# A change to a kernel

A Trainium2 kernel in Tile for eight cores. Each change is traced through the code before it is run; then its result is given, and at the end why.

## The reference

~~~python
import numpy as np
import jax
import jax.numpy as jnp
def _softmax(x, axis=-1):
    return jax.nn.softmax(x, axis=axis)
def _gelu(x):
    return jax.nn.gelu(x, approximate=True)
def _silu(x):
    return jax.nn.silu(x)
def _sigmoid(x):
    return jax.nn.sigmoid(x)
def _layernorm(x, axis=-1, eps=1e-05):
    m = jnp.mean(x, axis=axis, keepdims=True)
    v = jnp.var(x, axis=axis, keepdims=True)
    return (x - m) / jnp.sqrt(v + eps)
def _scatter_add(tgt, idx, src, axis=0):
    return tgt.at[idx].add(src)
def _segment_sum(src, seg, n):
    return jax.ops.segment_sum(src, seg, n)
kernel_name = 'mk_adaln_d1_jaxref_r8_395dfc'
def setup_float32(seed: int=0):
    np.random.seed(seed)
    _w = jnp.asarray
    def _L0_attn_setup():
        import jax, jax.numpy as jnp
        import numpy as np
        HEADS = 16
        KV_HEADS = 4
        DIM_HEAD = 64
        SCALE = DIM_HEAD ** (-0.5)
        def _rotate_half(x):
            x1, x2 = jnp.split(x, 2, axis=-1)
            return jnp.concatenate((-x2, x1), axis=-1)
        def _rope_freqs(n, d):
            inv_freq = 1.0 / 10000.0 ** (jnp.arange(0, d, 2, dtype=jnp.float32) / d)
            freqs = jnp.einsum('i,j->ij', jnp.arange(n, dtype=jnp.float32), inv_freq)
            return jnp.concatenate((freqs, freqs), axis=-1)
        key = jax.random.key(0)
        ks = jax.random.split(key, 4)
        b, n, dim = (2, 256, 128)
        inner = HEADS * DIM_HEAD
        s = dim ** (-0.5)
        return {'x': jax.random.normal(ks[0], (b, n, dim), jnp.float32), 'Wq': jax.random.normal(ks[1], (dim, inner), jnp.float32) * s, 'Wkv': jax.random.normal(ks[2], (dim, DIM_HEAD * KV_HEADS * 2), jnp.float32) * s, 'Wo': jax.random.normal(ks[3], (inner, dim), jnp.float32) * s, 'bo': jnp.zeros((dim,), jnp.float32)}
    _L0_attn_in = _L0_attn_setup()
    def _L0_ffn_setup():
        import jax, jax.numpy as jnp
        import numpy as np
        def _binarize(w):
            alpha = jax.lax.stop_gradient(jnp.mean(jnp.abs(w), axis=1, keepdims=True))
            bw = alpha * jnp.sign(w)
            return w + jax.lax.stop_gradient(bw - w)
        key = jax.random.key(0)
        k1, k2, k3, k4, k5 = jax.random.split(key, 5)
        D, H = (128, 512)
        x = jax.random.normal(k1, (64, 196, D), dtype=jnp.float32)
        w1 = jax.random.normal(k2, (H, D), dtype=jnp.float32) * 0.02
        b1 = jax.random.normal(k3, (H,), dtype=jnp.float32) * 0.02
        w2 = jax.random.normal(k4, (D, H), dtype=jnp.float32) * 0.02
        b2 = jax.random.normal(k5, (D,), dtype=jnp.float32) * 0.02
        return {'x': x, 'w1': w1, 'b1': b1, 'w2': w2, 'b2': b2}
    _L0_ffn_in = _L0_ffn_setup()
    _L0_c = _w((lambda *s: np.random.randn(*s).astype(np.float32) * 0.05)(16, 128))
    _L0_wmod = _w((lambda *s: np.random.randn(*s).astype(np.float32) * 0.05)(128, 6 * 128) * 128 ** (-0.5))
    _d = {'L0_attn_x': _L0_attn_in['x'], 'L0_attn_Wq': _L0_attn_in['Wq'], 'L0_attn_Wkv': _L0_attn_in['Wkv'], 'L0_attn_Wo': _L0_attn_in['Wo'], 'L0_attn_bo': _L0_attn_in['bo'], 'L0_ffn_w1': _L0_ffn_in['w1'], 'L0_ffn_b1': _L0_ffn_in['b1'], 'L0_ffn_w2': _L0_ffn_in['w2'], 'L0_ffn_b2': _L0_ffn_in['b2'], 'L0_c': _L0_c, 'L0_wmod': _L0_wmod}
    _x0 = _d['L0_attn_x']
    _d['L0_attn_x'] = jax.random.normal(jax.random.fold_in(jax.random.key(0), 1), (16, 256, 128), dtype=_x0.dtype)
    del _x0
    return _d
def reference_float32(L0_attn_x, L0_attn_Wq, L0_attn_Wkv, L0_attn_Wo, L0_attn_bo, L0_ffn_w1, L0_ffn_b1, L0_ffn_w2, L0_ffn_b2, L0_c, L0_wmod):
    def _L0_attn_ref(x, Wq, Wkv, Wo, bo):
        import jax, jax.numpy as jnp
        import numpy as np
        HEADS = 16
        KV_HEADS = 4
        DIM_HEAD = 64
        SCALE = DIM_HEAD ** (-0.5)
        def _rotate_half(x):
            x1, x2 = jnp.split(x, 2, axis=-1)
            return jnp.concatenate((-x2, x1), axis=-1)
        def _rope_freqs(n, d):
            inv_freq = 1.0 / 10000.0 ** (jnp.arange(0, d, 2, dtype=jnp.float32) / d)
            freqs = jnp.einsum('i,j->ij', jnp.arange(n, dtype=jnp.float32), inv_freq)
            return jnp.concatenate((freqs, freqs), axis=-1)
        b, n, dim = x.shape
        g = HEADS // KV_HEADS
        q = (x @ Wq).reshape(b, n, HEADS, DIM_HEAD).transpose(0, 2, 1, 3)
        kv = (x @ Wkv).reshape(b, n, 2 * KV_HEADS, DIM_HEAD)
        k = kv[:, :, :KV_HEADS].transpose(0, 2, 1, 3)
        v = kv[:, :, KV_HEADS:].transpose(0, 2, 1, 3)
        freqs = _rope_freqs(n, DIM_HEAD)
        cos, sin = (jnp.cos(freqs), jnp.sin(freqs))
        q = q * cos + _rotate_half(q) * sin
        k = k * cos + _rotate_half(k) * sin
        k = jnp.repeat(k, g, axis=1)
        v = jnp.repeat(v, g, axis=1)
        dots = jnp.einsum('bhid,bhjd->bhij', q, k) * SCALE
        attn = jax.nn.softmax(dots, axis=-1)
        out = jnp.einsum('bhij,bhjd->bhid', attn, v)
        out = out.transpose(0, 2, 1, 3).reshape(b, n, HEADS * DIM_HEAD)
        return out @ Wo + bo
    def _L0_ffn_ref(x, w1, b1, w2, b2):
        import jax, jax.numpy as jnp
        import numpy as np
        def _binarize(w):
            alpha = jax.lax.stop_gradient(jnp.mean(jnp.abs(w), axis=1, keepdims=True))
            bw = alpha * jnp.sign(w)
            return w + jax.lax.stop_gradient(bw - w)
        bw1 = _binarize(w1)
        h = jnp.einsum('bsd,hd->bsh', x, bw1) + b1
        h = jax.nn.gelu(h, approximate=False)
        bw2 = _binarize(w2)
        out = jnp.einsum('bsh,dh->bsd', h, bw2) + b2
        return out
    x = L0_attn_x
    mod = (_silu(L0_c) @ L0_wmod).reshape(L0_c.shape[0], 6, 1, -1)
    sa, ca, ga, sb, cb, gb = (mod[:, 0], mod[:, 1], mod[:, 2], mod[:, 3], mod[:, 4], mod[:, 5])
    ga = (2 * (ga >= 0) - 1) * jnp.maximum(jnp.abs(ga), 0.25)
    gb = (2 * (gb >= 0) - 1) * jnp.maximum(jnp.abs(gb), 0.25)
    h = _layernorm(x, axis=-1) * (1 + ca) + sa
    x = x + ga * _L0_attn_ref(h, L0_attn_Wq, L0_attn_Wkv, L0_attn_Wo, L0_attn_bo)
    h = _layernorm(x, axis=-1) * (1 + cb) + sb
    x = x + gb * _L0_ffn_ref(h, L0_ffn_w1, L0_ffn_b1, L0_ffn_w2, L0_ffn_b2)
    return x
_drawn_inputs = setup_float32
def setup_float32(seed=0):
    import zlib
    import numpy as np
    out = dict(_drawn_inputs(seed))
    spreads = {'L0_attn_bo': (0.0, 0.325)}
    factors = {'L0_ffn_w1': 6.708, 'L0_ffn_b1': 8.0, 'L0_ffn_w2': 6.502, 'L0_ffn_b2': 8.0}
    for name, (base, spread) in spreads.items():
        noise = np.random.default_rng([zlib.crc32(name.encode()), seed]).standard_normal(out[name].shape)
        drawn = base * np.exp(spread * noise) if base else spread * noise
        out[name] = jnp.asarray(drawn.astype(out[name].dtype))
    for name, factor in factors.items():
        out[name] = (out[name] * factor).astype(out[name].dtype)
    return out
def setup_inputs():
    return {k: jnp.asarray(v).astype(jnp.bfloat16) for k, v in setup_float32(0).items()}
def reference(**inputs):
    out = reference_float32(**{k: v.astype(jnp.float32) for k, v in inputs.items()})
    return jax.tree.map(lambda v: v.astype(jnp.bfloat16), out)
~~~

## The kernel

This version passes the check below. Lines that stand in the diff are not repeated here, as marked.

~~~python
import numpy as np
import ml_dtypes
import concourse.bass as bass
import concourse.tile as tile
from concourse import mybir
from concourse.libnrt import (
    PhysicalAddress,
    get_dma_mask_from_physical,
    logical_to_physical_core_id,
)
AF = mybir.ActivationFunctionType
OP = mybir.AluOpType
BF = mybir.dt.bfloat16
F32 = mybir.dt.float32
AX = mybir.AxisListType
EPS = 1e-5
# ... lines 17 to 27 stand in the diff
    return {"L0_attn_x": (mesh, None, None), "L0_c": (mesh, None)}
def _consts():
    ident = np.eye(128, dtype=np.float32)
    fold = np.zeros((128, 128), np.float32)
    for m in range(128):
        d = m if m < 64 else (m - 64 + 32) % 64
        fold[d, m] = 1.0
        fold[64 + (d + 32) % 64, m] = 1.0
    freq = 1.0 / 10000.0 ** (np.arange(0, 64, 2, dtype=np.float32) / 64)
    pos = np.array([2 * p + c for c in range(2) for p in range(128)], np.float32)
    ang = np.concatenate([freq, freq])[:, None] * pos[None, :]
    sign = np.where(np.arange(64) < 32, 1.0, -1.0)[:, None]
    table = np.concatenate([np.cos(ang), sign * np.sin(ang)], 0)
    return np.concatenate([ident, fold, table], 1).astype(ml_dtypes.bfloat16)
def kernel(tc, ins, outs):
    nc = tc.nc
    x, cin = ins["L0_attn_x"], ins["L0_c"]
    wq, wkv, wo = ins["L0_attn_Wq"], ins["L0_attn_Wkv"], ins["L0_attn_Wo"]
    w1, w2 = ins["L0_ffn_w1"], ins["L0_ffn_w2"]
    out = outs[0]
    cdram = nc.inline_tensor(_consts(), name="adaln_consts")
# ... lines 49 to 58 stand in the diff
        xb = [T([128, 2, 128], BF, f"x{b}") for b in range(2)]
        con = T([128, 512], BF, "con")
        cT = T([128, 2], BF, "cT")
        wmods = T([128, 768], BF, "wmods")
        wqs = [T([128, 4, 2, 64], BF, f"wqs{g}") for g in range(4)]
        wks = T([128, 4, 2, 64], BF, "wks")
        wvs = T([128, 256], BF, "wvs")
        wos = T([128, 8, 128], BF, "wos")
        w1s = T([128, 4, 128], BF, "w1s")
        w2s = T([128, 512], BF, "w2s")
        vec = T([128, 2], BF, "vec")
        b1c = T([128, 4], BF, "b1c")
        ones = T([128, 256], BF, "ones")
        epst = T([128, 1], F32, "epst")
        mhalf = T([128, 2], F32, "mhalf")
        ident, fold, rope = con[:, 0:128], con[:, 128:256], con[:, 256:512]
        def load_wq(eng, g, d):
            eng.dma_start(out=wqs[g][:, :, d, :], in_=wq[:, g * 256:(g + 1) * 256].rearrange("k (h e) -> k h e", h=4))
        def load_wk(eng, d):
            eng.dma_start(out=wks[:, :, d, :], in_=wkv[:, 0:256].rearrange("k (h e) -> k h e", h=4))
        nc.scalar.preload_act_table_set("natural_log_exp_and_others")
        nc.sync.dma_start(out=xb[0][:], in_=x[0].rearrange("(p c) d -> p c d", c=2))
        nc.scalar.dma_start(out=cT[:], in_=cin.rearrange("b d -> d b"), allow_slow_non_contiguous=True)
        nc.sync.dma_start(out=wmods[:], in_=ins["L0_wmod"][:, :])
        nc.scalar.dma_start(out=con[:], in_=cdram[:, :])
        load_wk(nc.sync, 0)
        load_wk(nc.scalar, 1)
        load_wq(nc.sync, 0, 0)
        load_wq(nc.sync, 0, 1)
        nc.gpsimd.dma_start(out=wvs[:], in_=wkv[:, 256:512])
        nc.gpsimd.dma_start(out=xb[1][:], in_=x[1].rearrange("(p c) d -> p c d", c=2))
        nc.gpsimd.dma_start(out=w1s[:], in_=w1.rearrange("(p c) d -> p c d", c=4))
        nc.gpsimd.dma_start(out=w2s[:], in_=w2[:, :])
        for g in (1, 2, 3):
            for d in range(2):
                load_wq(nc.sync, g, d)
        nc.sync.dma_start(out=wos[:], in_=wo.rearrange("(c p) d -> p c d", p=128))
        nc.sync.dma_start(out=vec[:, 0:1], in_=ins["L0_attn_bo"].rearrange("(p o) -> p o", o=1), allow_slow_non_contiguous=True)
        nc.sync.dma_start(out=vec[:, 1:2], in_=ins["L0_ffn_b2"].rearrange("(p o) -> p o", o=1), allow_slow_non_contiguous=True)
        nc.sync.dma_start(out=b1c[:], in_=ins["L0_ffn_b1"].rearrange("(p c) -> p c", c=4))
        ex = T([128, 2], F32, "ex")
        sc = T([128, 2], BF, "sc")
        mod = T([128, 6, 2], F32, "mod")
        ca1 = T([128, 2], F32, "ca1")
        cb1 = T([128, 2], F32, "cb1")
        xn = [T([128, 2, 128], BF, f"xn{b}") for b in range(2)]
        hT = [T([128, 256], BF, f"hT{b}") for b in range(2)]
        gcl = T([128, 2, 2], F32, "gcl")
        gt = T([128, 2, 2], F32, "gt")
        bgt = T([128, 2, 2], F32, "bgt")
        dg = T([128, 2, 3, 128], BF, "dg")
        gabc = T([128, 2, 128], BF, "gabc")
        wog = [T([128, 8, 128], BF, f"wog{b}") for b in range(2)]
        al = T([128, 5], F32, "al")
        ag = T([128, 2], F32, "ag")
        junk = T([128, 512], BF, "junk")
        sg1 = T([128, 4, 128], BF, "sg1")
        sg2 = T([128, 512], BF, "sg2")
        w1T = T([128, 512], BF, "w1T")
        w2T = [T([128, 4, 128], BF, f"w2T{b}") for b in range(2)]
        lg = [T([128, 2], F32, f"lg{b}") for b in range(2)]
# ... lines 120 to 126 stand in the diff
        qs = T([128, 8, 2, 4, 128], BF, "qs")
        ob = T([128, 8, 2, 256], BF, "ob")
        oT = T([128, 8, 2, 2, 128], BF, "oT")
        rcs = T([128, 8, 2, 4], F32, "rcs")
        mv = [T([128, 2, 2], F32, f"mv{b}") for b in range(2)]
        st = [T([128, 2, 6], F32, f"st{b}") for b in range(2)]
        rs = [T([128, 2], F32, f"rs{b}") for b in range(2)]
        mvt = [T([128, 2], F32, f"mvt{j}") for j in range(4)]
        stt = [T([128, 6], F32, f"stt{j}") for j in range(4)]
        rst = [T([128, 1], F32, f"rst{j}") for j in range(4)]
        vet = [T([128, 1], F32, f"vet{j}") for j in range(4)]
        x1 = [T([128, 128], F32, f"x1{j}") for j in range(4)]
        h2 = [T([128, 128], BF, f"h2{j}") for j in range(4)]
        h2T = [T([128, 128], BF, f"h2T{j}") for j in range(4)]
# ... lines 141 to 149 stand in the diff
            else:
                nc.vector.tensor_copy(out=out, in_=in_)
        def op_stat(e, b):
            for c in range(2):
                nc.vector.bn_stats(out=st[b][:, c, :], in_=xb[b][:, c, :])
            for c in range(2):
                nc.vector.bn_aggr(out=mv[b][:, c, :], in_=st[b][:, c, :])
        def op_rs(e, b):
            nc.scalar.activation(out=lg[b][:], in_=mv[b][:, :, 1], func=AF.Ln, bias=epst[:, 0:1])
            nc.scalar.activation(out=rs[b][:], in_=lg[b][:], func=AF.Exp, scale=-0.5)
        def op_xn(e, b):
            eng = nc.gpsimd if e == "G" else nc.vector
# ... lines 162 to 168 stand in the diff
            nc.vector.tensor_scalar(out=hT[b][:], in0=ps.pop(("tx", b))[:], scalar1=ca1[:, b:b + 1], scalar2=mod[:, 0, b:b + 1], op0=OP.mult, op1=OP.add)
        def op_mex(e):
            nc.scalar.activation(out=ex[:], in_=cT[:], func=AF.Exp, scale=-1.0)
        def op_msl(e):
            nc.vector.tensor_scalar_add(out=ex[:], in0=ex[:], scalar1=1.0)
# ... lines 174 to 180 stand in the diff
            mps = ps.pop("mm")
# ... lines 182 to 200 stand in the diff
            copy(e, va[:, 4 * b:4 * b + 4, :, 0:64], ps.pop(("vp", b))[:].rearrange("p k (g d) -> p g k d", g=4))
        def rope4(qc):
# ... lines 203 to 209 stand in the diff
            nc.vector.tensor_mul(out=qs[:, bg, qc], in0=ps.pop(("q", bg, qc))[:], in1=rope4(qc))
        def op_ra(e, bg, qc):
            qa = ps["qa", bg, qc] = wrk.tile([128, 4, 128], BF, name="qa", tag="qa", bufs=4)
# ... lines 213 to 231 stand in the diff
            nc.vector.tensor_mul(
                out=ob[:, bg, qc].rearrange("p (h d) -> p h d", h=4),
                in0=ps.pop(("p", bg, qc))[:, :, 0:64], in1=rcs[:, bg, qc].unsqueeze(2).to_broadcast([128, 4, 64]))
        def op_na(e, bg, qc):
            oa = ps["oa", bg, qc] = wrk.tile([128, 4, 64], BF, name="oa", tag="oa", bufs=4)
            nc.scalar.copy(out=oa[:], in_=ps["p", bg, qc][:, :, 0:64])
        def op_ng(e, bg, qc):
            nc.gpsimd.tensor_mul(
# ... lines 240 to 250 stand in the diff
        def op_oc(e, bg, n, qc):
# ... lines 252 to 266 stand in the diff
            nc.vector.tensor_scalar_add(out=vet[ch][:], in0=mvt[ch][:, 1:2], scalar1=EPS)
        def op_xc(e, ch):
            copy(e, x1[ch][:], ps["w", ch][:])
        def op_pw(e, ch):
            nc.gpsimd.tensor_tensor(out=rst[ch][:], in0=vet[ch][:], in1=mhalf[:, 0:1], op=OP.pow)
        def op_h2(e, ch):
# ... lines 273 to 288 stand in the diff
                nc.tensor.matmul(out=ps["hp", ch][:, k, :], lhsT=w1T[:, k * 128:(k + 1) * 128], rhs=h2T[ch][:], start=False, stop=k == 3)
# ... lines 290 to 297 stand in the diff
                nc.tensor.matmul(out=ps["f", ch][:], lhsT=hg[ch][:, k, :], rhs=w2T[ch // 2][:, k, :], start=False, stop=k == 3)
        def op_fin(e, ch):
            nc.vector.tensor_add(out=fin[:, ch * 128:(ch + 1) * 128], in0=ps.pop(("f", ch))[:], in1=x1[ch][:])
        def op_ck(e):
            r = rcs[:].rearrange("p s q h -> p (s q h)")
# ... lines 303 to 313 stand in the diff
            for i, j in ((0, 2), (1, 5)):
                nc.gpsimd.tensor_scalar(out=gt[:, i, :], in0=mod[:, j, :], scalar1=0.0, scalar2=2.0, op0=OP.is_ge, op1=OP.mult)
            nc.gpsimd.tensor_scalar_add(out=gt[:], in0=gt[:], scalar1=-1.0)
            for i, j in ((0, 2), (1, 5)):
                nc.gpsimd.tensor_mul(out=gcl[:, i, :], in0=gt[:, i, :], in1=mod[:, j, :])
            nc.gpsimd.tensor_scalar_max(out=gcl[:], in0=gcl[:], scalar1=0.25)
            nc.gpsimd.tensor_mul(out=gcl[:], in0=gcl[:], in1=gt[:])
        def diag(j, b, col):
            nc.gpsimd.tensor_scalar(out=dg[:, b, j, :], in0=ident, scalar1=col, scalar2=0.0, op0=OP.mult, op1=OP.add)
        def op_dga(e):
# ... lines 324 to 330 stand in the diff
        def op_wog(e, b):
            nc.gpsimd.tensor_mul(out=wog[b][:], in0=wos[:], in1=gabc[:, b, :].unsqueeze(1).to_broadcast([128, 8, 128]))
        def op_bgd(e):
            for i in range(2):
                nc.gpsimd.tensor_scalar(out=bgt[:, i, :], in0=gcl[:, i, :], scalar1=vec[:, i:i + 1], scalar2=None, op0=OP.mult)
            for b in range(2):
                diag(1, b, bgt[:, 0, b:b + 1])
                diag(2, b, bgt[:, 1, b:b + 1])
        def op_ab1(e):
            if e == "A":
                for c in range(4):
                    nc.scalar.activation(out=junk[:, c * 128:(c + 1) * 128], in_=w1s[:, c, :], func=AF.Abs, accum_out=al[:, c:c + 1])
            else:
                nc.vector.tensor_reduce(out=al[:, 0:4], in_=w1s[:], axis=AX.X, op=OP.add, apply_absolute_value=True)
        def op_ab2(e):
            if e == "A":
                nc.scalar.activation(out=junk[:], in_=w2s[:], func=AF.Abs, accum_out=al[:, 4:5])
            else:
                nc.vector.tensor_reduce(out=al[:, 4:5], in_=w2s[:], axis=AX.X, op=OP.add, apply_absolute_value=True)
        def op_sg1(e):
            nc.scalar.sign(out=sg1[:], in_=w1s[:])
        def op_sg2(e):
            nc.scalar.sign(out=sg2[:], in_=w2s[:])
        def op_al(e):
            for c in range(4):
                nc.gpsimd.tensor_scalar(out=sg1[:, c, :], in0=sg1[:, c, :], scalar1=al[:, c:c + 1], scalar2=1.0 / 128, op0=OP.mult, op1=OP.mult)
        def op_ag(e):
            nc.gpsimd.tensor_scalar(out=ag[:], in0=gcl[:, 1, :], scalar1=al[:, 4:5], scalar2=1.0 / 512, op0=OP.mult, op1=OP.mult)
# ... lines 359 to 371 stand in the diff
            copy(e, w2T[b][:].rearrange("p c d -> p (c d)"), ps.pop(("tw2", b))[:])
        table = {}
        for b in range(2):
            for n, f in (("stat", op_stat), ("rs", op_rs), ("xn", op_xn), ("tx", op_tx), ("ht", op_ht), ("vp", op_vp), ("vc", op_vc),
# ... lines 376 to 382 stand in the diff
                         ("hb", op_hb), ("hp", op_hp), ("gl", op_gl), ("fb", op_fb), ("f", op_f), ("fin", op_fin)):
                table[f"{n}{ch}"] = (f, ch)
        for bg in range(8):
            for qc in range(2):
# ... lines 387 to 395 stand in the diff
        for k in range(8):
            table[f"fl{k}"] = (op_fl,)
        for n, f in (("mex", op_mex), ("msl", op_msl), ("mm", op_mm), ("mcp", op_mcp), ("tbl", op_tbl), ("ck", op_ck), ("bp", op_bp), ("bs", op_bs),
# ... lines 399 to 405 stand in the diff
            nc.vector.memset(ones[:], 1.0)
            nc.vector.memset(epst[:], EPS)
# ... lines 408 to 425 stand in the diff
                    nc.vector.tensor_reduce(out=mx[:], in_=sx[:], axis=AX.X, op=OP.max)
                    nc.vector.tensor_scalar_mul(out=mx[:], in0=mx[:], scalar1=-0.125)
# ... lines 428 to 440 stand in the diff
                    rx = wrk.tile([128, 2], F32, name="rx", tag="rx")
                    nc.vector.reciprocal(out=rx[:], in_=ox[:, :, 64])
# ... lines 443 to 458 stand in the diff
                op_xc("V", ch)
                op_pw("G", ch)
# ... lines 461 to 476 stand in the diff
                r = arm.logical % 8
                base = arm.logical - r
                src = int(arm) % 128
                dst = logical_to_physical_core_id(base, arm.node_id_4)
                if r == 0:
                    tot = 0
                    for q in range(1, 8):
                        s = logical_to_physical_core_id(base + q, arm.node_id_4)
                        tot += bin(get_dma_mask_from_physical(s, dst)).count("1")
                    cc.wait_entry_barrier(synchronizes=[land[:, 1:8, :]])
                    pairs = out.rearrange("(r b) (p c) d -> b p r (c d)", b=2, c=2)
                    nc.sync.dma_start(out=pairs[0][:, 0, :], in_=land[:, 0, 0:256])
                    cc.wait_inc(recv[0], tot, acquire=[land[:, 1:8, 0:256]])
                    nc.sync.dma_start(out=pairs[0][:, 1:8, :], in_=land[:, 1:8, 0:256])
                    cc.wait_inc(recv[1], 2 * tot, acquire=[land[:, 1:8, 256:512]])
                    nc.sync.dma_start(out=pairs[1], in_=land[:, :, 256:512])
                else:
                    pa = PhysicalAddress.from_phys(dst, node_id=arm.node_id_4)
                    mask = get_dma_mask_from_physical(src, dst)
                    for lo, hi, sem in ((0, 256, recv[0]), (256, 384, recv[1]), (384, 512, recv[1])):
                        cc.remote_dma(land[:, r, lo:hi], fin[:, lo:hi], remote_sem=sem, pid=pa.pnc, routing_id=pa.rid, dma_engine_mask=mask)
~~~

## The check

Each version is built for the chip and then run in the instruction-level simulator with its race detector on. The run must end, and the outputs must be finite and agree with the reference within bounds. A version can fail by a data race, a semaphore race, a deadlock, NaN or inf, wrong values, a read of memory that it has not written, or a refusal by the build. The simulator fills memory that was never written with NaN and refuses most reads of bytes that still belong to an earlier tile. Tile gives a tile its slot at its first write; tiles of one tag take their slots in the order in which the code first writes them, while other ready work may be reordered; a deadlock over slots is found when the kernel is built. The race detector takes semaphore waits and drains, with what follows from them, as order. Queue order serves between TensorE's matmuls and transposes, except in the row-tile case below; on another engine it does not order a compute instruction's write after an earlier compute instruction's read, whatever the distance. It also counts as data races, when nothing orders them, two engines on one PSUM bank and 32-partition quadrant, reads included; two matmuls from different row tiles of one tiling mode into one bank and quadrant; and two Pool instructions in which different Q7 cores both read or both write the same 16 partitions, the cores being counted from each operand's start partition. A wait on an engine's compute instruction covers its earlier compute instructions. Most reads of SBUF or PSUM bytes last written under another tensor's name are refused, padding included.

## Change 1, to the kernel above

~~~diff
--- before.py
+++ after.py
@@ -17,11 +17,35 @@
 LO, HI = 1e-20, 1e20
 ET = mybir.EngineType
 ORDER = """
-stat0:V mex:A msl:V mm:P fl0:P rs0:A xn0:V mcp:V gate:G dga:G cb1:G tx0:P fl2:P fl3:P ht0:V q0.1:P ra0.1:A stat1:V rs1:A sg2:A q0.0:P r0.0:V fl1:P u0_0:P ur0_0:V u0_1:P ur0_1:V u0_23:P ur0_23:V gap:P gabc:A q1.1:P ra1.1:A q1.0:P r1.0:V q2.1:P r2.1:V sg1:A kp0_23:P xn1:G tx1:P ht1:V q2.0:P r2.0:V kc0_23:A s2.1.1:P e2.1.1:A q3.1:P r3.1:V rg0.1:G q3.0:P ra3.0:A rg3.0:G ab1:V al:G q4.0:P ra4.0:A rg4.0:G s2.1.0:P e2.1.0:A u1_23:P ur1_23:V u1_01:P ur1_01:V s3.1.0:P e3.1.0:A q7.0:P r7.0:V s3.1.1:P e3.1.1:A kp1_23:P kc1_23:V s3.0.1:P e3.0.1:A ab2:V ag:G vp0:P vc0:A s3.0.0:P e3.0.0:A q6.0:P r6.0:V s2.0.1:P e2.0.1:A vp1:P vc1:V p3.1:P rc3.1:V rg1.1:G kp0_0:P kc0_0:A s2.0.0:P e2.0.0:A p3.0:P rc3.0:V nm3.0:V s7.0.0:P e7.0.0:A kp0_1:P kc0_1:V q5.0:P r5.0:V s0.1.1:P e0.1.1:A q5.1:P r5.1:V s0.0.1:P e0.0.1:A p2.0:P rc2.0:V nm2.0:V s0.0.0:P e0.0.0:A w2a0:G tw20:P cw20:V s0.1.0:P e0.1.0:A kp1_01:P kc1_01:V s1.0.0:P e1.0.0:A wog0:G q7.1:P r7.1:V s1.0.1:P e1.0.1:A na3.1:A ng3.1:G p0.0:P rc0.0:V nm0.0:V s1.1.1:P e1.1.1:A s4.0.1:P e4.0.1:A q6.1:P r6.1:V q4.1:P r4.1:V s1.1.0:P e1.1.0:A tw1:P s5.0.0:P e5.0.0:A p1.0:P rc1.0:V na1.0:A w2a1:G s5.0.1:P e5.0.1:A cw1:V p1.1:P rc1.1:V na1.1:A s4.0.0:P e4.0.0:A tw21:P cw21:V p2.1:P rc2.1:V nm2.1:V s6.0.1:P e6.0.1:A p5.0:P rc5.0:V na5.0:A t2.0+:P oc2.0+:V wog1:G s6.0.0:P e6.0.0:A p4.0:P s7.0.1:P e7.0.1:A ng1.1:G rc4.0:V nm4.0:V t2.1+:P oc2.1+:V s7.1.0:P e7.1.0:A p6.0:P rc6.0:V nm6.0:V s5.1.0:P e5.1.0:A ng5.0:G t4.0+:P oc4.0+:V s4.1.0:P e4.1.0:A p0.1:P s5.1.1:P e5.1.1:A ng1.0:G t0.0+:P oc0.0+:V p7.0:P rc7.0:V nm7.0:V s4.1.1:P e4.1.1:A bgd:G wb0:P wo2.0+:P t1.1:P oc1.1:A s6.1.0:P e6.1.0:A rc0.1:V nm0.1:V p5.1:P rc5.1:V na5.1:A ng5.1:G s6.1.1:P e6.1.1:A t0.1:P oc0.1:V p4.1:P rc4.1:V nm4.1:V s7.1.1:P e7.1.1:A tbl:A t6.0+:P oc6.0+:V wo0.0+:P st2_0:V pw0:G xc0:A p6.1:P rc6.1:V nm6.1:V wb2:P wo6.0+:P wo4.0+:P p7.1:P rc7.1:V na7.1:A ng7.1:G t4.1+:P oc4.1+:A st2_2:V pw2:G xc2:A wb1:P wo1.1:P wo2.1+:P wo0.1:P hb2:P h2_0:V t2_0:P fb0:P st2_1:V xc1:A pw1:G hh0:V wb3:P wo4.1+:P t6.1+:P h2_1:G ck:V hb0:P hp0:P h2_2:V oc6.1+:V bp:P bs:V t2_2:P wo6.1+:P hh2:V t2_1:P hp2:P st2_3:V pw3:G hh1:V gl0:A f0:P fin0:V hb1:P xc3:A h2_3:V hp1:P fb2:P fb1:P gl2:A f2:P fin2:V hb3:P t2_3:P hh3:V gl1:A f1:P LOAD fin1:V fb3:P IF hp3:P gl3:A f3:P fin3:V
+stat0:V mex:A msl:V mm:P@0 fl0:P@0 fl1:P@1 rs0:A xn0:V tx0:P@1 fl2:P@0 mcp:V gate:G ht0:V dga:G stat1:V rs1:A
+fl3:P@1 u0_0:P@0 ur0_0:V u0_1:P@1 ur0_1:V q0.0:P@0 ra0.0:A rg0.0:G vp0:P@1 xn1:V tx1:P@0 vc0:A ab2:A ab1:V
+gap:P@1 gabc:A q1.1:P@0 sg2:A ht1:V u1_23:P@1 r1.1:V ur1_23:V kd1_23:D q2.0:P@0 r2.0:V sg1:A q1.0:P@1 r1.0:V
+ag:G kd0_0:D ka0_0:G s0.0.1:P@0 u1_01:P@0 ur1_01:V e0.0.1:A s0.0.0:P@1 e0.0.0:A q0.1:P@1 r0.1:V w2a0:G
+tw20:P@0 cw20:A q2.1:P@0 r2.1:V kd0_1:D ka0_1:G s1.0.1:P@0 e1.0.1:A s1.0.0:P@1 e1.0.0:A wog0:G u0_23:P@1
+ur0_23:V p0.0:P@0 q3.1:P@0 r3.1:V s1.1.0:P@0 e1.1.0:A s1.1.1:P@1 e1.1.1:A q4.0:P@1 ra4.0:A rc0.0:V nm0.0:V
+p1.0:P@1 rc1.0:V kp0_23:P@0 kc0_23:V ka1_23:G s0.1.0:P@0 e0.1.0:A p1.1:P@0 rc1.1:V nm1.1:V s0.1.1:P@1 e0.1.1:A
+q4.1:P@1 r4.1:V q7.0:P@0 r7.0:V na1.0:A s3.1.0:P@0 e3.1.0:A al:G tw1:P@1 cw1:V s2.1.1:P@1 e2.1.1:A q5.1:P@1
+ra5.1:A p0.1:P@0 rc0.1:V nm0.1:V s3.1.1:P@0 e3.1.1:A q6.1:P@0 r6.1:V s2.1.0:P@1 e2.1.0:A ng1.0:G t0.0+:P@0
+oc0.0+:V q5.0:P@1 r5.0:V s2.0.1:P@0 q6.0:P@0 r6.0:V e2.0.1:A s6.1.0:P@1 e6.1.0:A p2.1:P@1 rc2.1:V rg4.0:G
+s2.0.0:P@0 e2.0.0:A rg5.1:G q7.1:P@1 ra7.1:A p3.1:P@0 rc3.1:V nm3.1:V q3.0:P@0 r3.0:V kd1_01:D ka1_01:G
+s5.1.0:P@1 e5.1.0:A s4.1.0:P@0 e4.1.0:A vp1:P@1 vc1:A t0.1+:P@1 s3.0.0:P@1 e3.0.0:A nm2.1:V t2.1+:P@0
+s3.0.1:P@0 e3.0.1:A p2.0:P@0 bgd:G wb1:P@0 s5.0.1:P@1 e5.0.1:A oc2.1+:V wo2.1+:P p3.0:P@1 s5.0.0:P@0 e5.0.0:A
+oc0.1+:V wo0.1+:P s4.0.1:P@1 e4.0.1:A rc2.0:V nm2.0:V wb0:P@1 wo0.0+:P rg7.1:G s4.1.1:P@0 e4.1.1:A rc3.0:V
+nm3.0:V st2_1:V xc1:V p5.0:P@0 rc5.0:V nm5.0:V s6.0.1:P@1 e6.0.1:A t2.0+:P@0 oc2.0+:V s6.0.0:P@0 e6.0.0:A
+wog1:G p4.1:P@1 rc4.1:V nm4.1:V s6.1.1:P@1 e6.1.1:A wo2.0+:P st2_0:V pw1:G h2_1:G t2_1:P@1 s5.1.1:P@0 e5.1.1:A
+p6.0:P@0 rc6.0:V nm6.0:V xc0:A s7.0.0:P@1 e7.0.0:A p6.1:P@1 rc6.1:V nm6.1:V s4.0.0:P@0 e4.0.0:A p5.1:P@0
+t6.0:P@0 oc6.0:A s7.1.1:P@1 e7.1.1:A rc5.1:V nm5.1:V wb3:P@0 s7.1.0:P@0 e7.1.0:A cb1:G hh1:V p4.0:P@1 rc4.0:V
+na4.0:A pw0:G h2_0:G t2_0:P@0 hh0:V t6.1:P@1 oc6.1:V ph7.1.1:P@0 rch7.1.1:V nmh7.1.1:V s7.0.1:P@1 hb1:P@0
+ph7.1.0:P@1 rch7.1.0:V nmh7.1.0:V t4.1+:P@0 oc4.1+:V wo6.1:P ph7.0.0:P@0 rch7.0.0:V ng4.0:G t4.0+:P@1 oc4.0+:V
+e7.0.1:A tbl:A ph7.0.1:P@1 rch7.0.1:V hb2:P@1 nmh7.0.0:V th7.1.0:P@0 och7.1.0:A hp1:P gl1:A th7.1.1:P@1
+wb2:P@1 wo4.1+:P nmh7.0.1:V th7.0.1:P@0 och7.0.1:A woh7.1.0:P och7.1.1:V woh7.1.1:P th7.0.0:P@1 och7.0.0:A
+wo4.0+:P wo6.0:P ck:V bp:P@0 st2_3:V pw3:G woh7.0.1:P woh7.0.0:P st2_2:V pw2:G hb0:P@0 hp0:P bs:V fb1:P@0 f1:P
+xc3:A h2_3:V t2_3:P@1 fin1:V fb0:P@1 LOAD w2a1:G gl0:A f0:P xc2:A h2_2:V t2_2:P@0 fb2:P@0 hh3:V fin0:V hh2:V
+hb3:P@0 tw21:P@1 cw21:V fb3:P@1 IF hp2:P hp3:P gl2:A f2:P fin2:V gl3:A f3:P fin3:V
 """.split()
 GUARD_ENGINES = [ET.PE, ET.Activation, ET.DVE, ET.Pool, ET.SP]
 WARM = 13
-TAILS = 3
+BEFORE = [0, 1]
 COMPUTE = {ET.PE, ET.Activation, ET.DVE, ET.Pool}
 def input_shard_spec():
     mesh = ("core_a", "core_b", "hbm")
@@ -49,10 +73,7 @@
     with (
         tc.sbuf_pool(name="cst", bufs=1) as cst,
         tc.sbuf_pool(name="wrk", bufs=2) as wrk,
-        tc.psum_pool(name="ps_s", bufs=2) as ps_s,
-        tc.psum_pool(name="ps_m", bufs=3) as ps_m,
-        tc.psum_pool(name="ps_o", bufs=2) as ps_o,
-        tc.psum_pool(name="ps_t", bufs=1) as ps_t,
+        tc.psum_pool(name="ps", bufs=1) as psp,
     ):
         def T(shape, dt, name):
             return cst.tile(shape, dt, name=name)
@@ -120,7 +141,6 @@
         w2a = [T([128, 512], BF, f"w2a{b}") for b in range(2)]
         cl = T([128, 64], F32, "cl")
         bad = T([128, 64], BF, "bad")
-        bs = T([1, 1], F32, "bs")
         flag = T([1, 1], mybir.dt.int32, "flag")
         kk = T([128, 8, 256], BF, "kk")
         va = T([128, 8, 2, 65], BF, "va")
@@ -141,9 +161,12 @@
         hg = [T([128, 4, 128], BF, f"hg{j}") for j in range(4)]
         land = T([128, 8, 512], BF, "land")
         fin = land[:, 0, :]
+        slot = [""]
+        def PS(cls, shape, dt, name):
+            return psp.tile(shape, dt, name=name, tag=cls + slot[0])
         ps = {}
         pTs = {}
-        left = [4] * 4
+        left = [8] * 4
         def copy(e, out, in_):
             if e == "A":
                 nc.scalar.copy(out=out, in_=in_)
@@ -162,7 +185,7 @@
             for c in range(2):
                 eng.tensor_scalar(out=xn[b][:, c, :], in0=xb[b][:, c, :], scalar1=mv[b][:, c, 0:1], scalar2=rs[b][:, c:c + 1], op0=OP.subtract, op1=OP.mult)
         def op_tx(e, b):
-            tp = ps["tx", b] = ps_t.tile([128, 256], BF, name="tp", tag="t")
+            tp = ps["tx", b] = PS("t", [128, 256], BF, "tp")
             for c in range(2):
                 nc.tensor.transpose(out=tp[:, c * 128:(c + 1) * 128], in_=xn[b][:, c, :], identity=ident)
         def op_ht(e, b):
@@ -174,7 +197,7 @@
             nc.vector.reciprocal(out=ex[:], in_=ex[:])
             nc.vector.tensor_mul(out=sc[:], in0=ex[:], in1=cT[:])
         def op_mm(e):
-            mps = ps["mm"] = ps_t.tile([128, 6, 2], F32, name="mps", tag="t")
+            mps = ps["mm"] = PS("t", [128, 6, 2], F32, "mps")
             for j in range(6):
                 nc.tensor.matmul(out=mps[:, j, :], lhsT=wmods[:, j * 128:(j + 1) * 128], rhs=sc[:], start=True, stop=True)
         def op_mcp(e):
@@ -182,19 +205,27 @@
             nc.vector.tensor_scalar_add(out=ca1[:], in0=mps[:, 1, :], scalar1=1.0)
             nc.vector.tensor_copy(out=mod[:], in_=mps[:])
         def op_u(e, b, g0, n):
-            u = ps["u", b, g0] = ps_m.tile([128, n, 256], F32, name="u", tag="m")
+            u = ps["u", b, g0] = PS("m", [128, n, 256], F32, "u")
             for k in range(n):
                 nc.tensor.matmul(out=u[:, k, :], lhsT=wks[:, g0 + k].rearrange("p d e -> p (d e)"), rhs=hT[b][:], start=True, stop=True)
         def op_ur(e, b, g0, n):
             ur = ps["ur", b, g0] = wrk.tile([128, n, 256], BF, name="ur", tag="ur", bufs=5)
             nc.vector.tensor_mul(out=ur[:], in0=ps.pop(("u", b, g0))[:], in1=rope.unsqueeze(1).to_broadcast([128, n, 256]))
         def op_kp(e, b, g0, n):
-            kp = ps["kp", b, g0] = ps_m.tile([128, n, 256], F32, name="kp", tag="m")
+            kp = ps["kp", b, g0] = PS("m", [128, n, 256], F32, "kp")
             nc.tensor.matmul(out=kp[:], lhsT=fold, rhs=ps.pop(("ur", b, g0))[:], start=True, stop=True)
+        def op_kd(e, b, g0, n):
+            ur = ps["ur", b, g0]
+            us = ps["us", b, g0] = wrk.tile([128, n, 256], BF, name="us", tag="us", bufs=4)
+            for a in range(4):
+                nc.sync.dma_start(out=us[32 * a:32 * a + 32], in_=ur[96 - 32 * a:128 - 32 * a])
+        def op_ka(e, b, g0, n):
+            eng = nc.gpsimd if e == "G" else nc.vector
+            eng.tensor_add(out=kk[:, 4 * b + g0:4 * b + g0 + n, :], in0=ps.pop(("ur", b, g0))[:], in1=ps.pop(("us", b, g0))[:])
         def op_kc(e, b, g0, n):
             copy(e, kk[:, 4 * b + g0:4 * b + g0 + n, :], ps.pop(("kp", b, g0))[:])
         def op_vp(e, b):
-            vp = ps["vp", b] = ps_m.tile([128, 2, 256], F32, name="vp", tag="m")
+            vp = ps["vp", b] = PS("m", [128, 2, 256], F32, "vp")
             for kc in range(2):
                 nc.tensor.matmul(out=vp[:, kc, :], lhsT=hT[b][:, kc * 128:(kc + 1) * 128], rhs=wvs[:], start=True, stop=True)
         def op_vc(e, b):
@@ -203,7 +234,7 @@
             return rope[:, qc * 128:(qc + 1) * 128].unsqueeze(1).to_broadcast([128, 4, 128])
         def op_q(e, bg, qc):
             b, g = divmod(bg, 4)
-            qp = ps["q", bg, qc] = ps_m.tile([128, 4, 128], F32, name="qp", tag="m")
+            qp = ps["q", bg, qc] = PS("m", [128, 4, 128], F32, "qp")
             for h in range(4):
                 nc.tensor.matmul(out=qp[:, h, :], lhsT=wqs[g][:, h].rearrange("p d e -> p (d e)"), rhs=hT[b][:, qc * 128:(qc + 1) * 128], start=True, stop=True)
         def op_r(e, bg, qc):
@@ -213,19 +244,40 @@
             nc.scalar.copy(out=qa[:], in_=ps.pop(("q", bg, qc))[:])
         def op_rg(e, bg, qc):
             nc.gpsimd.tensor_mul(out=qs[:, bg, qc], in0=ps.pop(("qa", bg, qc))[:], in1=rope4(qc))
-        def op_s(e, bg, qc, kc):
+        def op_s(e, bg, qc, j):
             if (bg, qc) not in pTs:
-                pTs[bg, qc] = wrk.tile([128, 2, 4, 128], BF, name="pT", tag="pT", bufs=16)
-            sp = ps["s", bg, qc, kc] = ps_s.tile([128, 512], F32, name="sp", tag="s")
-            nc.tensor.matmul(out=sp[:], lhsT=kk[:, bg, kc * 128:(kc + 1) * 128], rhs=qs[:, bg, qc].rearrange("p h q -> p (h q)"), start=True, stop=True)
-        def op_e(e, bg, qc, kc):
-            nc.scalar.activation(out=pTs[bg, qc][:, kc].rearrange("p h q -> p (h q)"), in_=ps.pop(("s", bg, qc, kc))[:], func=AF.Exp, scale=0.125)
+                pTs[bg, qc] = wrk.tile([128, 2, 2, 2, 128], BF, name="pT", tag="pT", bufs=16)
+            sp = ps["s", bg, qc, j] = PS("s", [128, 2, 256], F32, "sp")
+            for kc in range(2):
+                nc.tensor.matmul(out=sp[:, kc, :], lhsT=kk[:, bg, kc * 128:(kc + 1) * 128], rhs=qs[:, bg, qc, 2 * j:2 * j + 2].rearrange("p h q -> p (h q)"), start=True, stop=True)
+        def op_e(e, bg, qc, j):
+            nc.scalar.activation(out=pTs[bg, qc][:, j].rearrange("p k h q -> p (k h q)"), in_=ps.pop(("s", bg, qc, j))[:].rearrange("p k n -> p (k n)"), func=AF.Exp, scale=0.125)
+        def heads(op, bg, qc, hs):
+            pT = pTs[bg, qc]
+            for i, h in enumerate(hs):
+                for kc in range(2):
+                    nc.tensor.matmul(out=op[:, i, :], lhsT=pT[:, h // 2, kc, h % 2, :], rhs=va[:, bg, kc, :], start=kc == 0, stop=kc == 1)
         def op_p(e, bg, qc):
-            pT = pTs.pop((bg, qc))
-            op = ps["p", bg, qc] = ps_o.tile([128, 4, 65], F32, name="op", tag="o")
-            for h in range(4):
-                for kc in range(2):
-                    nc.tensor.matmul(out=op[:, h, :], lhsT=pT[:, kc, h, :], rhs=va[:, bg, kc, :], start=kc == 0, stop=kc == 1)
+            op = ps["p", bg, qc] = PS("o", [128, 4, 65], F32, "op")
+            heads(op, bg, qc, range(4))
+        def op_ph(e, bg, qc, j):
+            op = ps["ph", bg, qc, j] = PS("o", [128, 2, 65], F32, "op")
+            heads(op, bg, qc, (2 * j, 2 * j + 1))
+        def op_rch(e, bg, qc, j):
+            nc.vector.reciprocal(out=rcs[:, bg, qc, 2 * j:2 * j + 2], in_=ps["ph", bg, qc, j][:, :, 64])
+        def op_nmh(e, bg, qc, j):
+            nc.vector.tensor_mul(
+                out=ob[:, bg, qc, j * 128:(j + 1) * 128].rearrange("p (h d) -> p h d", h=2),
+                in0=ps.pop(("ph", bg, qc, j))[:, :, 0:64], in1=rcs[:, bg, qc, 2 * j:2 * j + 2].unsqueeze(2).to_broadcast([128, 2, 64]))
+        def op_th(e, bg, qc, j):
+            tp = ps["th", bg, qc, j] = PS("t", [128, 128], BF, "tp")
+            nc.tensor.transpose(out=tp[:], in_=ob[:, bg, qc, j * 128:(j + 1) * 128], identity=ident)
+        def op_och(e, bg, qc, j):
+            copy(e, oT[:, bg, qc, j, :], ps.pop(("th", bg, qc, j))[:])
+        def op_woh(e, bg, qc, j):
+            b, g = divmod(bg, 4)
+            left[2 * b + qc] -= 1
+            nc.tensor.matmul(out=ps["w", 2 * b + qc][:], lhsT=oT[:, bg, qc, j, :], rhs=wog[b][:, 2 * g + j, :], start=False, stop=left[2 * b + qc] == 0)
         def op_rc(e, bg, qc):
             nc.vector.reciprocal(out=rcs[:, bg, qc], in_=ps["p", bg, qc][:, :, 64])
         def op_nm(e, bg, qc):
@@ -240,11 +292,11 @@
                 out=ob[:, bg, qc].rearrange("p (h d) -> p h d", h=4),
                 in0=ps.pop(("oa", bg, qc))[:], in1=rcs[:, bg, qc].unsqueeze(2).to_broadcast([128, 4, 64]))
         def op_fl(e, n=1):
-            warm = ps_o.tile([128, 256], F32, name="warm", tag="o")
+            warm = PS("o", [128, 256], F32, "warm")
             for _ in range(n):
                 nc.tensor.matmul(out=warm[:], lhsT=ones[:, 0:128], rhs=ones[:], start=True, stop=True)
         def op_t(e, bg, n, qc):
-            tp = ps["t", bg, qc] = ps_t.tile([128, n, 2, 128], BF, name="tp", tag="t")
+            tp = ps["t", bg, qc] = PS("t", [128, n, 2, 128], BF, "tp")
             for k in range(n):
                 for j in range(2):
                     nc.tensor.transpose(out=tp[:, k, j, :], in_=ob[:, bg + k, qc, j * 128:(j + 1) * 128], identity=ident)
@@ -252,15 +304,15 @@
             copy(e, oT[:, bg:bg + n, qc], ps.pop(("t", bg, qc))[:])
         def op_wb(e, ch):
             b, qc = divmod(ch, 2)
-            wp = ps["w", ch] = ps_m.tile([128, 128], F32, name="wp", tag="m")
+            wp = ps["w", ch] = PS("m", [128, 128], F32, "wp")
             nc.tensor.matmul(out=wp[:], lhsT=ones[:, 0:128], rhs=dg[:, b, 1, :], start=True, stop=False)
             nc.tensor.matmul(out=wp[:], lhsT=ident, rhs=xb[b][:, qc, :], start=False, stop=False)
         def op_wo(e, bg, n, qc):
             for k in range(bg, bg + n):
                 b, g = divmod(k, 4)
-                left[2 * b + qc] -= 1
                 for j in range(2):
-                    nc.tensor.matmul(out=ps["w", 2 * b + qc][:], lhsT=oT[:, k, qc, j, :], rhs=wog[b][:, 2 * g + j, :], start=False, stop=j == 1 and left[2 * b + qc] == 0)
+                    left[2 * b + qc] -= 1
+                    nc.tensor.matmul(out=ps["w", 2 * b + qc][:], lhsT=oT[:, k, qc, j, :], rhs=wog[b][:, 2 * g + j, :], start=False, stop=left[2 * b + qc] == 0)
         def op_st2(e, ch):
             nc.vector.bn_stats(out=stt[ch][:], in_=ps["w", ch][:])
             nc.vector.bn_aggr(out=mvt[ch][:], in_=stt[ch][:])
@@ -273,16 +325,15 @@
             eng = nc.gpsimd if e == "G" else nc.vector
             eng.tensor_scalar(out=h2[ch][:], in0=x1[ch][:], scalar1=mvt[ch][:, 0:1], scalar2=rst[ch][:, 0:1], op0=OP.subtract, op1=OP.mult)
         def op_t2(e, ch):
-            tp = ps["t2", ch] = ps_t.tile([128, 128], BF, name="tp2", tag="t")
+            tp = ps["t2", ch] = PS("t", [128, 128], BF, "tp2")
             nc.tensor.transpose(out=tp[:], in_=h2[ch][:], identity=ident)
         def op_hh(e, ch):
             b = ch // 2
             nc.vector.tensor_scalar(out=h2T[ch][:], in0=ps.pop(("t2", ch))[:], scalar1=cb1[:, b:b + 1], scalar2=mod[:, 3, b:b + 1], op0=OP.mult, op1=OP.add)
         def op_tbl(e):
-            pass
+            nc.scalar.preload_act_table_set("gelu_and_others")
         def op_hb(e, ch):
-            pool, tag = (ps_s, "s") if e == "P" else (ps_m, "m")
-            hp = ps["hp", ch] = pool.tile([128, 4, 128], F32, name="hp", tag=tag)
+            hp = ps["hp", ch] = PS("s" if e == "P" else "m", [128, 4, 128], F32, "hp")
             nc.tensor.matmul(out=hp[:], lhsT=ident, rhs=b1c[:].unsqueeze(2).to_broadcast([128, 4, 128]), start=True, stop=False)
         def op_hp(e, ch):
             for k in range(4):
@@ -290,8 +341,7 @@
         def op_gl(e, ch):
             nc.scalar.activation(out=hg[ch][:], in_=ps.pop(("hp", ch))[:], func=AF.Gelu)
         def op_fb(e, ch):
-            pool, tag = (ps_o, "o") if e == "P" else (ps_m, "m")
-            fp = ps["f", ch] = pool.tile([128, 128], F32, name="fp", tag=tag)
+            fp = ps["f", ch] = PS("o" if e == "P" else "m", [128, 128], F32, "fp")
             nc.tensor.matmul(out=fp[:], lhsT=ones[:, 0:128], rhs=dg[:, ch // 2, 2, :], start=True, stop=False)
         def op_f(e, ch):
             for k in range(4):
@@ -303,11 +353,10 @@
             nc.vector.tensor_scalar(out=cl[:], in0=r, scalar1=LO, scalar2=HI, op0=OP.max, op1=OP.min)
             nc.vector.tensor_tensor(out=bad[:], in0=cl[:], in1=r, op=OP.not_equal)
         def op_bp(e):
-            bp = ps["bp"] = ps_t.tile([128, 64], F32, name="bp", tag="t")
+            bp = ps["bp"] = PS("t", [128, 64], F32, "bp")
             nc.tensor.matmul(out=bp[:], lhsT=ones[:, 0:128], rhs=bad[:], start=True, stop=True)
         def op_bs(e):
-            nc.vector.tensor_reduce(out=bs[:], in_=ps.pop("bp")[0:1, :], axis=AX.X, op=OP.add)
-            nc.vector.tensor_copy(out=flag[:], in_=bs[:])
+            nc.vector.tensor_reduce(out=flag[:], in_=ps.pop("bp")[0:1, :], axis=AX.X, op=OP.max)
         def op_cb1(e):
             nc.gpsimd.tensor_scalar_add(out=cb1[:], in0=mod[:, 4, :], scalar1=1.0)
         def op_gate(e):
@@ -324,7 +373,7 @@
             for b in range(2):
                 diag(0, b, gcl[:, 0, b:b + 1])
         def op_gap(e):
-            gap = ps["gap"] = ps_t.tile([128, 2, 128], F32, name="gap", tag="t")
+            gap = ps["gap"] = PS("t", [128, 2, 128], F32, "gap")
             nc.tensor.matmul(out=gap[:], lhsT=ones[:, 0:128], rhs=dg[:, :, 0, :], start=True, stop=True)
         def op_gabc(e):
             copy(e, gabc[:], ps.pop("gap")[:])
@@ -359,13 +408,13 @@
         def op_w2a(e, b):
             nc.gpsimd.tensor_scalar(out=w2a[b][:], in0=sg2[:], scalar1=ag[:, b:b + 1], scalar2=0.0, op0=OP.mult, op1=OP.add)
         def op_tw1(e):
-            tw = ps["tw1"] = ps_t.tile([128, 512], BF, name="tw", tag="t")
+            tw = ps["tw1"] = PS("t", [128, 512], BF, "tw")
             for c in range(4):
                 nc.tensor.transpose(out=tw[:, c * 128:(c + 1) * 128], in_=sg1[:, c, :], identity=ident)
         def op_cw1(e):
             copy(e, w1T[:], ps.pop("tw1")[:])
         def op_tw2(e, b):
-            tw = ps["tw2", b] = ps_t.tile([128, 512], BF, name="tw", tag="t")
+            tw = ps["tw2", b] = PS("t", [128, 512], BF, "tw")
             for c in range(4):
                 nc.tensor.transpose(out=tw[:, c * 128:(c + 1) * 128], in_=w2a[b][:].rearrange("d (p c) -> d c p", c=4)[:, c, :], identity=ident)
         def op_cw2(e, b):
@@ -376,7 +425,7 @@
                          ("wog", op_wog), ("w2a", op_w2a), ("tw2", op_tw2), ("cw2", op_cw2)):
                 table[f"{n}{b}"] = (f, b)
             for g in ("0", "1", "01", "23", "2", "3"):
-                for n, f in (("u", op_u), ("ur", op_ur), ("kp", op_kp), ("kc", op_kc)):
+                for n, f in (("u", op_u), ("ur", op_ur), ("kp", op_kp), ("kc", op_kc), ("kd", op_kd), ("ka", op_ka)):
                     table[f"{n}{b}_{g}"] = (f, b, int(g[0]), len(g))
         for ch in range(4):
             for n, f in (("wb", op_wb), ("st2_", op_st2), ("xc", op_xc), ("pw", op_pw), ("h2_", op_h2), ("t2_", op_t2), ("hh", op_hh),
@@ -387,9 +436,9 @@
                 u = f"{bg}.{qc}"
                 for n, f in (("q", op_q), ("r", op_r), ("p", op_p), ("rc", op_rc), ("nm", op_nm), ("ra", op_ra), ("rg", op_rg), ("na", op_na), ("ng", op_ng)):
                     table[n + u] = (f, bg, qc)
-                for kc in range(2):
-                    table[f"s{u}.{kc}"] = (op_s, bg, qc, kc)
-                    table[f"e{u}.{kc}"] = (op_e, bg, qc, kc)
+                for j in range(2):
+                    for n, f in (("s", op_s), ("e", op_e), ("ph", op_ph), ("rch", op_rch), ("nmh", op_nmh), ("th", op_th), ("och", op_och), ("woh", op_woh)):
+                        table[f"{n}{u}.{j}"] = (f, bg, qc, j)
                 for n, f in (("t", op_t), ("oc", op_oc), ("wo", op_wo)):
                     table[n + u] = (f, bg, 1, qc)
                     table[n + u + "+"] = (f, bg, 2, qc)
@@ -399,7 +448,9 @@
                      ("cb1", op_cb1), ("gate", op_gate), ("dga", op_dga), ("gap", op_gap), ("gabc", op_gabc), ("bgd", op_bgd), ("ab1", op_ab1), ("ab2", op_ab2),
                      ("sg1", op_sg1), ("sg2", op_sg2), ("al", op_al), ("ag", op_ag), ("tw1", op_tw1), ("cw1", op_cw1)):
             table[n] = (f,)
-        def run(name, e):
+        def run(item):
+            name, eng = item.split(":")
+            e, _, slot[0] = eng.partition("@")
             f, *args = table[name]
             f(e, *args)
         with tc.manual_schedule(engines=COMPUTE):
@@ -408,18 +459,20 @@
             nc.gpsimd.memset(mhalf[:], -0.5)
             for b in range(2):
                 nc.gpsimd.memset(va[:, 4 * b:4 * b + 4, :, 64:65], 1.0)
+            slot[0] = "0"
             op_fl("P", WARM)
             cut = ORDER.index("IF")
             for item in ORDER[:cut]:
                 if item == "LOAD":
                     vals = nc.values_load(flag[0:1, 0:1], engines=GUARD_ENGINES, min_val=0, max_val=8192)
                 else:
-                    run(*item.split(":"))
+                    run(item)
         def exact_group(bg):
+            slot[0] = "0"
             one = bass.ds(bg, 1)
             for qc in range(2):
                 for hp in range(2):
-                    sx = ps_m.tile([128, 2, 256], F32, name="sx", tag="m")
+                    sx = PS("m", [128, 2, 256], F32, "sx")
                     for h in range(2):
                         nc.tensor.matmul(out=sx[:, h, :], lhsT=qs[:, one, qc, 2 * hp + h, :].rearrange("p o q -> p (o q)"), rhs=kk[:, one, :].rearrange("p o k -> p (o k)"), start=True, stop=True)
                     mx = wrk.tile([128, 2], F32, name="mx", tag="mx")
@@ -428,13 +481,13 @@
                     pq = wrk.tile([128, 2, 256], BF, name="pq", tag="pq")
                     for h in range(2):
                         nc.scalar.activation(out=pq[:, h, :], in_=sx[:, h, :], func=AF.Exp, scale=0.125, bias=mx[:, h:h + 1])
-                    tp = ps_t.tile([128, 2, 2, 128], BF, name="tx", tag="t")
+                    tp = PS("t", [128, 2, 2, 128], BF, "tx")
                     for h in range(2):
                         for kc in range(2):
                             nc.tensor.transpose(out=tp[:, h, kc, :], in_=pq[:, h, kc * 128:(kc + 1) * 128], identity=ident)
                     pt = wrk.tile([128, 2, 2, 128], BF, name="pt", tag="pt")
                     nc.vector.tensor_copy(out=pt[:], in_=tp[:])
-                    ox = ps_m.tile([128, 2, 65], F32, name="ox", tag="m")
+                    ox = psp.tile([128, 2, 65], F32, name="ox", tag="m1")
                     for h in range(2):
                         for kc in range(2):
                             nc.tensor.matmul(out=ox[:, h, :], lhsT=pt[:, h, kc, :], rhs=va[:, one, kc, :].rearrange("p o d -> p (o d)"), start=kc == 0, stop=kc == 1)
@@ -443,16 +496,17 @@
                     nc.vector.tensor_mul(
                         out=ob[:, one, qc, hp * 128:(hp + 1) * 128].rearrange("p o (h d) -> p (o h) d", h=2),
                         in0=ox[:, :, 0:64], in1=rx[:].unsqueeze(2).to_broadcast([128, 2, 64]))
-                tt = ps_t.tile([128, 2, 128], BF, name="tt", tag="t")
+                tt = PS("t", [128, 2, 128], BF, "tt")
                 for j in range(2):
                     nc.tensor.transpose(out=tt[:, j, :], in_=ob[:, one, qc, j * 128:(j + 1) * 128].rearrange("p o q -> p (o q)"), identity=ident)
                 nc.vector.tensor_copy(out=oT[:, one, qc].rearrange("p o j q -> p (o j) q"), in_=tt[:])
         with tc.If(vals > 0):
             with tc.For_i(0, 8, 1) as bg:
                 exact_group(bg)
+            slot[0] = "0"
             for ch in range(4):
                 b, qc = divmod(ch, 2)
-                left[ch] = 4
+                left[ch] = 8
                 op_wb("P", ch)
                 op_wo("P", 4 * b, 4, qc)
                 op_st2("V", ch)
@@ -461,16 +515,18 @@
                 op_h2("V", ch)
                 op_t2("P", ch)
                 op_hh("V", ch)
-            for ch in range(TAILS):
+            for ch in BEFORE:
+                slot[0] = "1"
                 op_hb("X", ch)
                 op_hp("P", ch)
                 op_gl("A", ch)
+                slot[0] = "0"
                 op_fb("X", ch)
                 op_f("P", ch)
                 op_fin("V", ch)
         with tc.manual_schedule(engines=COMPUTE):
             for item in ORDER[cut + 1:]:
-                run(*item.split(":"))
+                run(item)
         with tc.collective(replica_groups=[list(range(8))], shared_outs=[land[:, 1:8, :]], sems=2) as cc:
             recv = cc.sems
             for arm in tc.SwitchCoreId([ET.Pool, ET.SP], n=128):
~~~

### Trace

1. Hunks in order.
- ORDER: new sequence. Each allocating PE item carries `@0`/`@1`. `kd`, `ka` and half-group `ph/rch/nmh/th/och/woh` items are new. `TAILS` becomes `BEFORE = [0, 1]`.
- Pools: four PSUM pools become one, `bufs=1`, with tags class+slot through `PS`.
- `bs` SBUF tile removed. `left` becomes 8.
- `tx, mm, u, kp, vp, q` allocate through `PS`. `op_kd`/`op_ka` are added with tag `us`, bufs 4.
- `op_s/op_e` split by head pair `j`; `pT` is reshaped. `heads`, `op_ph` and the other half ops are added.
- `op_wo` counts per matmul. `op_tbl` preloads the gelu set. `op_bs` reduces with max straight into int32 `flag`.
- The table gains the new ops and `run` parses `@`. `exact_group` and the If body fix slots.

2. PSUM space. Tags used are t0, t1, m0, m1, o0, o1, s0, s1: eight tags of one bank, 8 × 2 KiB = 16 KiB, exactly the size the Trainium skill's PSUM page gives. Would an item without `@` make a ninth tag? On PE those are `wo`, `woh`, `hp`, `f`, which allocate nothing, and the items of the other engines take no PSUM tile. WARM sets slot "0"; `exact_group` and the If set theirs. Largest tiles: `sp` [128,2,256] F32, `hp` [128,4,128] F32, both 2048 B. It fits.

3. With one buffer per tag, does any first write precede the last reader of the tile before it? That would deadlock a manually ordered PE if the reader waits, directly or not, on PE work behind that write.
- t0: mm(mcp), tx1(ht1), tw20(cw20), t0.0+(oc), t2.1+(oc), t2.0+(oc), t6.0(oc6.0), t2_0(hh0), t4.1+(oc), th7.1.0(och), th7.0.1(och), bp(bs), t2_2(hh2). Each reader stands before the next writer.
- t1: tx0(ht0), gap(gabc), tw1(cw1), t0.1+(oc0.1+), t2_1(hh1), t6.1(oc6.1), t4.0+(oc), th7.1.1(och7.1.1), th7.0.0(och), t2_3(hh3), tw21(cw21). Ordered likewise.

4. m tags.
- m0: u0_1, q0.0(ra0.0), q1.1(r1.1), q2.0, u1_01, q2.1, q3.1, kp0_23(kc), q7.0, q6.1, q6.0, q3.0, wb1(st2_1, xc1), wb3(st2_3, xc3). `xc1:V` precedes `wb3:P@0`.
- m1: u0_0, vp0(vc0), u1_23(ur1_23), q1.0, q0.1, u0_23, q4.0(ra4.0), q4.1, q5.1(ra5.1), q5.0, q7.1(ra7.1), vp1(vc1), wb0(st2_0, xc0), wb2(st2_2, xc2). `xc0:A` precedes `wb2:P@1`. No inversion.

5. o and s tags.
- o0: the WARM tile, fl0, fl2, p0.0, p1.1, p0.1, p3.1, p2.0, p5.0, p6.0, p5.1, ph7.1.1, ph7.0.0, fb1, fb2. `nmh7.0.0:V` precedes fb1; `fin1` precedes fb2.
- o1: fl1, fl3, p1.0(na1.0), p2.1(nm2.1), p3.0, p4.1, p6.1, p4.0(na4.0), ph7.1.0, ph7.0.1, fb0, fb3. `nm2.1` comes before `p3.0`; `fin0` before fb3.
- s: every `s` tile's `e` precedes the next tile of its slot. At the end, s0 is s7.1.0(e7.1.0), hb1(gl1), hb0(gl0), hb3; s1 is s7.0.1(e7.0.1), hb2. `gl0:A` stands before `hb3:P@0`.
The listed order never makes PE wait on something behind it.

6. Fold by DMA: does `us[32a:32a+32] = ur[96-32a:128-32a]` equal the fold matrix? Output row 0 in `fold`: ur[0]+ur[96]; here us[0]=ur[96]. Row 32: ur[32]+ur[64]; us[32]=ur[64]. Row 70: d=38, sum ur[38]+ur[70]; us[70]=ur[38]. Row 96: ur[0]+ur[96]; us[96]=ur[0]. Equal. Both versions round one sum to bf16.

7. Are `us` bytes complete and ordered? a=0..3 cover rows 0..127. The four `kd` calls make four `us` tiles against bufs 4, and five `ur` tiles meet bufs 5, so nothing recycles. `ka` reads after four DMAs on distinct partition ranges; Tile tracks those dependencies and emits the DMA semaphores. The Pool add has SBUF operands only, all from partition 0, so each core stays on its own 16 partitions. kk rows: 0 and 1 by `ka0_*`, 2-3 by `kc0_23`, 4-5 by `ka1_01`, 6-7 by `ka1_23`, each before its first `s` (s6.1.0 after ka1_23, s5.1.0 after ka1_01).

8. Layout of `pT`. `op_e` writes `pT[:, j]` as (k h q) from `sp` [kc][2 heads × 128]; `heads` reads `pT[:, h // 2, kc, h % 2, :]`. For h=3, kc=1: pair 1, chunk 1, second head. It matches. `ph7.1.1` runs after e7.1.1 and reads only j=1, and `ph7.0.1` after e7.0.1. Sixteen tiles, bufs 16. Within a bank each start/stop pair finishes before the next `start`, so clearing has_written costs no open sum. All sixteen q tiles appear, each with r or ra+rg before its `s`.

9. Output accumulation. Chunk 3: wo4.1+ takes 4, wo6.1 takes 2, woh7.1.0 and woh7.1.1 take 2: left 8→0. Chunk 2 counts the same, finishing with woh7.0.0. Chunks 0 and 1: two `+` items of 4. `woh` uses `wog[b][:, 2*g+j]` as `wo` does. st2_3 stands after woh7.1.1, and st2_2 after woh7.0.0. Every `th` follows its `nmh`, every `woh` its `och`.

10. `ck`, `bp`, `bs`. All 14 `rc` and four `rch` come before `ck`, so rcs is fully written. Max over columns of counts 0..128 is positive exactly when the sum is; counts are exact in int32. The builder's low-precision check is named for accumulation, and max accumulates nothing; the printed lines do not show its code. `flag` is written before `LOAD`.

11. If branch. Live across it are hb2 (s1), hb3 (s0), fb2 (o0), fb3 (o1). The branch uses only m0, m1, t0, whose readers xc3, xc2, hh2 come before IF. It redoes chunks 0 and 1 to `fin`, and chunks 2 and 3 to `hh`; hp2, hp3, f2, f3 follow outside. Could a stale gelu set spoil Exp there? The Trainium skill says a load is placed before each activation that needs one. Outside, `tbl` follows the last `e7.0.1`.

12. Remaining inputs. w2a0 follows ag, ab2, sg2; tw1 follows al, sg1; `cb1:G` precedes `hh1`; w2T[1] is written by cw21 before f2. SBUF growth is 4 KiB for `us`.

13. Weighing: no fault found. The riskiest new access is PE reusing a single-buffered bank, closed by each reader standing earlier in ORDER. Small doubt remains over the int32 reduce. The forecast is a pass.

Verdict before the run: it passes the check (chance of passing: 86 in 100).

### Result

The version passed the check.

## Why change 1 passed

A near version gave wrong values:

~~~text
AssertionError: relative error 5.174337e-02 > 2e-2
assert 0.051743365418004145 < 0.02
~~~

From that version to this one:

~~~diff
--- before.py
+++ after.py
@@ -218,6 +218,6 @@
             ur = ps["ur", b, g0]
             us = ps["us", b, g0] = wrk.tile([128, n, 256], BF, name="us", tag="us", bufs=4)
-            nc.sync.dma_start(out=us[0:64], in_=ur[64:128])
-            nc.sync.dma_start(out=us[64:128], in_=ur[0:64])
+            for a in range(4):
+                nc.sync.dma_start(out=us[32 * a:32 * a + 32], in_=ur[96 - 32 * a:128 - 32 * a])
         def op_ka(e, b, g0, n):
             eng = nc.gpsimd if e == "G" else nc.vector
~~~

The riskiest place is the rotary fold for keys, which `op_kd` and `op_ka` do without the matmul for six of the eight key groups: `kd0_0`, `kd0_1`, `kd1_23` and `kd1_01`. Only `kp0_23` still multiplies by `fold`.

The rule is in the code: `fold[d, m] = 1.0` and `fold[64 + (d + 32) % 64, m] = 1.0`, with d = m below 64 and (m - 64 + 32) % 64 above. Row 0 must be ur[0] + ur[96], row 32 ur[32] + ur[64], row 64 ur[32] + ur[64], and row 96 ur[0] + ur[96].

`us[32 * a:32 * a + 32]` from `ur[96 - 32 * a:128 - 32 * a]` reverses the four 32-row blocks, so us[0], us[32], us[64] and us[96] are ur[96], ur[64], ur[32] and ur[0]. Added to `ur`, that is the fold.

The near version swapped whole halves. Then us[0] = ur[64] and us[64] = ur[0], so a cosine product met the sine product of its own dimension instead of the one 32 away. Keys stayed finite but wrongly rotated, and the run reported a relative error of 5.174337e-02 against 2e-2. Only these copies differ between the two versions, so they account for the failure.

On a chip. No chip run of this version is shown, and a pass in the simulator leaves that open.

The trace in hindsight. The forecast was right. Step 6 decided it: its rows 0, 32, 70 and 96 recompute correctly, and rows 0 and 96 already rule out the half swap.

Step 4 is false in two entries: "m0: u0_1" and "m1: u0_0". The code has `u0_0:P@0` and `u0_1:P@1`. The order still holds, since `ur0_0:V` stands before `q0.0:P@0` and `ur0_1:V` before `vp0:P@1`.

The result settles the doubt in step 10: the build accepted the max reduce into int32 `flag`. The pass also agrees with the slot order of steps 3 to 5.

To carry over. When copies between partitions and an add replace a permutation matmul, work out the matrix's source row for one output row in every block the copies move, and compare it with the copy's slices.
